# A change to a kernel

A Trainium2 kernel in raw Bass. Each change is traced through the code before it is run; then its result is given, and at the end why.

## The inputs

From the reference program:

~~~python
kernel_name = 'mk_sandwich_d1_jaxref_r4_e679bc'
_drawn_inputs = setup_inputs
def setup_inputs(seed: int=0):
    np.random.seed(seed)
    _w = jnp.asarray
    def _L0_attn_setup():
        import jax, jax.numpy as jnp
        import numpy as np
        HIDDEN = 512
        N_HEADS = 16
        HEAD_DIM = HIDDEN // N_HEADS
        BATCH = 2
        SEQ = 512
        key = jax.random.key(seed)
        ks = jax.random.split(key, 9)
        std = HIDDEN ** (-0.5)
        inp = {'hidden_states': jax.random.normal(ks[0], (BATCH, SEQ, HIDDEN), dtype=jnp.float32), 'q_w': jax.random.normal(ks[1], (HIDDEN, HIDDEN), dtype=jnp.float32) * std, 'k_w': jax.random.normal(ks[2], (HIDDEN, HIDDEN), dtype=jnp.float32) * std, 'v_w': jax.random.normal(ks[3], (HIDDEN, HIDDEN), dtype=jnp.float32) * std, 'o_w': jax.random.normal(ks[4], (HIDDEN, HIDDEN), dtype=jnp.float32) * std, 'q_b': jnp.zeros((HIDDEN,), dtype=jnp.float32), 'k_b': jnp.zeros((HIDDEN,), dtype=jnp.float32), 'v_b': jnp.zeros((HIDDEN,), dtype=jnp.float32), 'o_b': jnp.zeros((HIDDEN,), dtype=jnp.float32)}
        return inp
    _L0_attn_in = _L0_attn_setup()
    def _L0_ffn_setup():
        import jax, jax.numpy as jnp
        import numpy as np
        HIDDEN = 512
        INTER = 2048
        BATCH, LOCAL_SEQ = (2, 1024)
        key = jax.random.key(seed)
        k1, k2, k3 = jax.random.split(key, 3)
        h_shard = jax.random.normal(k1, (BATCH, LOCAL_SEQ, HIDDEN), dtype=jnp.float32)
        w_gate_up = jax.random.normal(k2, (2 * INTER, HIDDEN), dtype=jnp.float32) * 0.02
        w_down = jax.random.normal(k3, (HIDDEN, INTER), dtype=jnp.float32) * 0.02
        return {'h_shard': h_shard, 'w_gate_up': w_gate_up, 'w_down': w_down}
    _L0_ffn_in = _L0_ffn_setup()
    _d = {'L0_attn_hidden_states': _L0_attn_in['hidden_states'], 'L0_attn_q_w': _L0_attn_in['q_w'], 'L0_attn_k_w': _L0_attn_in['k_w'], 'L0_attn_v_w': _L0_attn_in['v_w'], 'L0_attn_o_w': _L0_attn_in['o_w'], 'L0_attn_q_b': _L0_attn_in['q_b'], 'L0_attn_k_b': _L0_attn_in['k_b'], 'L0_attn_v_b': _L0_attn_in['v_b'], 'L0_attn_o_b': _L0_attn_in['o_b'], 'L0_ffn_w_gate_up': _L0_ffn_in['w_gate_up'], 'L0_ffn_w_down': _L0_ffn_in['w_down']}
    _x0 = _d['L0_attn_hidden_states']
    _d['L0_attn_hidden_states'] = jax.random.normal(jax.random.fold_in(jax.random.key(seed), 1), (2, 1024, 512), dtype=_x0.dtype)
    del _x0
    return _d
def setup_inputs(seed=0):
    import zlib
    import numpy as np
    out = dict(_drawn_inputs(seed))
    spreads = {'L0_attn_q_b': (0.0, 0.1),
     'L0_attn_k_b': (0.0, 0.1),
     'L0_attn_v_b': (0.0, 0.1),
     'L0_attn_o_b': (0.0, 0.1)}
    factors = {}
    for name, (base, spread) in spreads.items():
        noise = np.random.default_rng([zlib.crc32(name.encode()), seed]).standard_normal(out[name].shape)
        drawn = base * np.exp(spread * noise) if base else spread * noise
        out[name] = jnp.asarray(drawn.astype(out[name].dtype))
    for name, factor in factors.items():
        out[name] = (out[name] * factor).astype(out[name].dtype)
    return out
~~~

## The kernel

This version passes the check below. Parts that the changes do not touch are left out, as marked.

~~~python
import concourse.bass as bass
from concourse import mybir
from contextlib import ExitStack
import numpy as np
F32 = mybir.dt.float32
F32R = mybir.dt.float32r
BF16 = mybir.dt.bfloat16
ALU = mybir.AluOpType
ACT = mybir.ActivationFunctionType
AX = mybir.AxisListType
P = 128
BATCH, SEQ, HID = 2, 1024, 512
HEADS, HD = 16, 32
INTER = 2048
KT = HID // P
TT = SEQ // P
CH = 512
NCH = SEQ // CH
UNITS = HEADS // 2
QK_ROWS = 3 * HD
ROWS = QK_ROWS + 2
SCALE = float(1.0 / np.sqrt(np.float32(HD)))
MASKED = -1.0e30
EPS = 1e-5
RING = 4
X_SLOTS = 6
DMA = 16
CHUNKS = INTER // P
BLK = 512
BLOCKS = BATCH * SEQ // BLK
BT = BLK // P
GU = 2 * P
STEPS = [(c, kt, max(0, kt * P - c * CH)) for c in range(NCH) for kt in range((c + 1) * CH // P)]
NST = len(STEPS)
CHUNK_END = [max(j for j, s in enumerate(STEPS) if s[0] == c) for c in range(NCH)]
MAXES = [(h, t, 1) for h in range(2) for t in range(TT // 2)] + [(h, t, 2) for h in range(2) for t in range(TT // 2, TT)]
MAX_OFF = [sum(m[2] for m in MAXES[:n]) for n in range(len(MAXES))]
BANKS_MAX = sum(m[2] for m in MAXES)
EARLY = TT
PROJECT_STEP = 6
STAGE_STEP = max(j for j, st in enumerate(STEPS) if st[0] == 0 or st[1] < TT // 2)
DONE = (2, 4, 6, 8, 8, 8, 9, 11, 13, 15, 16, 16)
BEFORE = DONE[PROJECT_STEP]
COPY_STEP = 8
AT_NORM = 4
SPLIT_K = 2
STACK_DMAS = 2 * 6
ALL_UNITS = BATCH * UNITS
LAG_X = 2
AHEAD_X = 6
PROJECT_AFTER = {TT - 1: ((0, 0),), TT: ((0, 1),), 2 * TT - 3: ((1, 0),)}
START, _v = [], 0
for _t in range(2 * TT):
    START.append(("X", _t))
    for _p in PROJECT_AFTER.get(_t, ()):
        START.append(("P", _p))
        START += [("pad", _p)] * _p[0]
    if _t >= AHEAD_X - 1 and _t not in PROJECT_AFTER and _v < TT:
        START.append(("V", _v))
        _v += 1
assert _v == TT
PER_UNIT = BANKS_MAX + 2 + NCH
OFF_PROJ = MAX_OFF[BEFORE]
AHEAD_V = 3
LAG_T = (2, 3)
FIRST_CHUNKS = (("O", 2), ("O", 5))
MID = [("V", t) for t in range(AHEAD_V)]
END = []
for _seq, _lag in ((MID, LAG_T[0]), (END, LAG_T[1])):
    for _t in range(TT + _lag):
        if _t < TT:
            _seq.append(("O", _t))
        if _seq is MID and _t + AHEAD_V < TT:
            _seq.append(("V", _t + AHEAD_V))
        if _t >= _lag:
            _seq.append(("T", _t - _lag))
assert (2 * PER_UNIT) % RING == 0
def use_body(g):
    start = len(START) + (PER_UNIT - 2 if g >= 0 else 0)
    return start + max(g, 0) * PER_UNIT + (len(MID) if g >= UNITS else 0) - (2 if g == ALL_UNITS - 1 else 0)
USE_MID = use_body(UNITS - 1) + PER_UNIT
USE_END = use_body(ALL_UNITS - 1)
USES = USE_END + len(END)
def use_max_rows(g):
    return use_body(g) + BANKS_MAX + (2 if 0 <= g < ALL_UNITS - 2 else 0)
def use_of_p(g, c):
    return START.index(("P", (g, c)))
def use_of_xt(e):
    return START.index(("X", e))
def use_of(kind, b, t):
    if kind == "V" and b == 0:
        return START.index(("V", t))
    if kind == "V" or b == 0:
        return USE_MID + MID.index((kind, t))
    return USE_END + END.index((kind, t))
NORMS = 3 * BATCH * TT
ROOTS = 2 * TT + BATCH * (TT + 1)
def at(const, per, i):
    return const if i is None else i * per + const
def build(nc, x, qk_w, v_w, o_w, v_b, o_b, gu_w, dn_w, x1_dram, out):
    ctx = ExitStack()
    with ctx:
        def sb(stack, name, shape, dt=F32):
            return stack.enter_context(nc.sbuf_tensor(name, shape, dt))
        def sem(name):
            return ctx.enter_context(nc.semaphore(name))
        xt_hi = sb(ctx, "xt_hi", [P, BATCH, KT, SEQ], F32R)
        xt_lo = sb(ctx, "xt_lo", [P, BATCH, KT, SEQ], F32R)
        ident = sb(ctx, "ident", [P, P])
        ident_bf = sb(ctx, "ident_bf", [P, P], BF16)
        mask_q = sb(ctx, "mask_q", [P, P], BF16)
        mask_k = sb(ctx, "mask_k", [P, P], BF16)
        ones = sb(ctx, "ones", [P, HD])
        eps = sb(ctx, "eps", [P, 1])
        unused = sb(ctx, "unused", [P, 1])
        stats = sb(ctx, "stats", [P, BT, 6])
        mv = sb(ctx, "mv", [P, BT, 2])
        std = sb(ctx, "std", [P, BT])
        rstd = sb(ctx, "rstd", [P, BT])
        x_in = sb(ctx, "x_in", [P, X_SLOTS, HID])
        start = ExitStack()
        with start:
            vo_raw = sb(start, "vo_raw", [P, 2, KT, HID])
        att = ExitStack()
        with att:
            q_stack = sb(att, "q_stack", [P, 2, 2, SEQ], F32R)
            k_stack = sb(att, "k_stack", [P, 2, 2, SEQ], F32R)
            st_hi = sb(att, "st_hi", [P, NCH, CH], F32R)
            st_lo = sb(att, "st_lo", [P, NCH, CH], F32R)
            qk_raw = sb(att, "qk_raw", [P, 2, KT * P + 1])
            qk_hi = sb(att, "qk_hi", [P, 2, KT, P], F32R)
            qk_lo = sb(att, "qk_lo", [P, 2, KT, P], F32R)
            vw_hi = sb(att, "vw_hi", [P, KT, HID], F32R)
            vw_lo = sb(att, "vw_lo", [P, KT, HID], F32R)
            v = sb(att, "v", [P, TT, HID])
            v_pair = sb(att, "v_pair", [P, 2, TT, 2 * HD])
            attn = sb(att, "attn", [P, KT, SEQ])
            outs_sums = sb(att, "outs_sums", [P, 2, CH])
            v_bias = sb(att, "v_bias", [P, HID])
            m_full = sb(att, "m_full", [P, TT, 2])
            m_cols = sb(att, "m_cols", [P, TT, P // HD, HD], F32R)
            ow_hi = sb(att, "ow_hi", [P, KT, HID], F32R)
            ow_lo = sb(att, "ow_lo", [P, KT, HID], F32R)
            o_bias = sb(att, "o_bias", [P, HID])
            probs = sb(att, "probs", [P, 2, 2, CH])
        y, x1 = probs[:, 0], probs[:, 1]
        outs, sums = outs_sums[:, 0], outs_sums[:, 1]
# ... lines 148 to 162 left out
        ps = ctx.enter_context(nc.psum_tensor("ps", [P, 8, CH], F32))
        ps_cols = ps.rearrange("p b c -> p (b c)")
        ST_BANK, ACC_BANK = RING, RING + 2
        G_BANK, U_BANK = 4, 6
# ... lines 167 to 179 left out
        bank_full = sem("bank_full")
        bank_free = sem("bank_free")
        late_full = sem("late_full")
        late_free = sem("late_free")
# ... lines 184 to 220 left out
        def _(sp):
            sp.dma_start(v_bias[:, :], v_b.partition_broadcast(P)).then_inc(consts_loaded, DMA)
            sp.dma_start(o_bias[:, :], o_b.partition_broadcast(P)).then_inc(consts_loaded, DMA)
            def load_x(n):
                before = n - X_SLOTS
                if before >= 4 * TT:
                    sp.wait_ge(out_ready, before - 4 * TT + 1)
                elif before >= 2 * TT:
                    sp.wait_ge(x1_ready, before - 2 * TT + 1)
                elif before >= 0:
                    sp.wait_ge(xn_ready, before + 1)
                e = n % (2 * TT)
                src = x1_dram if n >= 4 * TT else x
                sp.dma_start(x_in[:, n % X_SLOTS, :], src[e * P:(e + 1) * P, :]).then_inc(x_loaded[n % X_SLOTS], DMA)
            def load_qk(g, i=None):
                if g >= 2:
                    sp.wait_ge(bank_free, at(use_body(g - 2) - PER_UNIT + 1, 2 * PER_UNIT, i))
                u = g % UNITS
                src = qk_w[u] if i is None else qk_w[bass.ds(i * 2 + u, 1)].rearrange("a p n -> (a p) n")
                sp.dma_start(qk_raw[:, g % 2, :], src).then_inc(qk_loaded[g % 2], DMA)
            def load_stack(g, c, i=None):
                s = g % 2
                cols = slice(c * CH, (c + 1) * CH)
                for h in range(2):
                    q, k = slice(h * HD, (h + 1) * HD), slice((2 + h) * HD, (3 + h) * HD)
                    for stack, rows, part in ((q_stack, q, (st_hi, st_lo, st_hi)), (k_stack, k, (st_hi, st_hi, st_lo))):
                        for n, src in enumerate(part):
                            sp.dma_start(stack[n * HD:(n + 1) * HD, s, h, cols].bitcast(F32), src[rows, c, :].bitcast(F32)).then_inc(stack_loaded[s][c], DMA)
            def body(g, i=None):
                if g + 2 < ALL_UNITS:
                    load_qk(g + 2, i)
                if g + 1 < ALL_UNITS:
                    sp.wait_ge(late_free, at(g + 1, 2, i))
                    load_stack(g + 1, 1, i)
                if g + 2 < ALL_UNITS:
                    sp.wait_ge(bank_free, at(use_body(g) + OFF_PROJ + 1, 2 * PER_UNIT, i))
                    load_stack(g + 2, 0, i)
            def residual(b, extra):
                for t in range(X_SLOTS):
                    load_x((2 + b) * TT + t)
                for t in range(TT):
                    e = b * TT + t
                    sp.wait_ge(x1_ready, e + 1)
                    sp.dma_start(x1_dram[e * P:(e + 1) * P, :], x1[:, e % 2, :]).then_inc(x1_stored[e % 2], DMA)
                    if t + X_SLOTS < TT:
                        load_x((2 + b) * TT + t + X_SLOTS)
                    extra(t)
# ... lines 268 to 276 left out
            sp.wait_ge(vo_split, 1)
            sp.wait_ge(bank_free, use_of_p(0, 0) + 1)
            load_stack(0, 0)
            for n in range(TT + X_SLOTS, 2 * TT):
                load_x(n)
            sp.wait_ge(bank_free, use_of_p(0, 1) + 1)
            load_stack(0, 1)
            sp.wait_ge(vo_split, 2)
            sp.wait_ge(bank_free, use_of_p(1, 0) + 1)
            load_stack(1, 0)
            for b in range(BATCH):
# ... lines 288 to 294 left out
            def of_turn(w, c, i):
                return w[c] if i is None else w[bass.ds(i * 2 + c, 1)].rearrange("a p n -> (a p) n")
            def load_gu(n, c, i=None):
                if n >= 2:
                    sp.wait_ge(gu_split, at(n - 1, 2, i))
                sp.dma_start(gu_raw[:, n % 2], of_turn(gu_w, c, i)).then_inc(gu_loaded[n % 2], DMA)
            def load_dn(n, c, i=None):
                if n >= 2:
                    sp.wait_ge(dn_split, at(n - 1, 2, i))
                sp.dma_start(dn_raw[:, n % 2], of_turn(dn_w, c, i)).then_inc(dn_loaded[n % 2], DMA)
# ... lines 305 to 307 left out
            def first_weights(t):
                for n in range(2):
                    if t == 2:
                        load_dn(n, n)
                    elif t == 5:
                        load_gu(2 + n, 2 + n)
# ... lines 314 to 316 left out
            def finish(blk):
                for t in range(BT):
                    load_x(2 * BATCH * TT + blk * BT + t)
                for t in range(BT):
                    e = blk * BT + t
                    sp.wait_ge(out_ready, e + 1)
                    sp.dma_start(out[e * P:(e + 1) * P, :], out_t[:, e % 2, :]).then_inc(out_stored[e % 2], DMA)
# ... lines 324 to 340 left out
        def _(pool):
# ... lines 342 to 346 left out
            nc.gpsimd.memset(m_cols[:, :, :, :].bitcast(F32), 0.0).then_inc(pool_hi, 1)
            pool.wait_ge(pool_hi, 6)
            nc.gpsimd.affine_select(out=ident[:, :], in_=ident[:, :], compare_op=ALU.not_equal, fill=1.0,
                                    base=0, pattern=[[-1, P]], channel_multiplier=1).then_inc(pool_hi, 1)
            nc.gpsimd.affine_select(out=mask_q[:, :], in_=mask_q[:, :], compare_op=ALU.is_ge, fill=MASKED,
                                    base=0, pattern=[[-1, P]], channel_multiplier=1).then_inc(pool_hi, 1)
            nc.gpsimd.affine_select(out=mask_k[:, :], in_=mask_k[:, :], compare_op=ALU.is_ge, fill=MASKED,
                                    base=0, pattern=[[1, P]], channel_multiplier=-1).then_inc(pool_hi, 1)
            pool.wait_ge(pool_hi, 9)
            nc.gpsimd.tensor_copy(ident_bf[:, :], ident[:, :]).then_inc(consts_made, 1)
            pool.wait_ge(consts_made, 1)
            nc.gpsimd.memset(k_stack[QK_ROWS:ROWS, :, :, :].bitcast(F32), 1.0).then_inc(consts_made, 1)
            pool.wait_ge(consts_made, 2)
            made = [9]
            def split(hi, lo, raw, done):
                nc.gpsimd.tensor_copy(hi, raw).then_inc(pool_hi, 1)
                made[0] += 1
                pool.wait_ge(pool_hi, made[0])
                nc.gpsimd.tensor_tensor(lo, raw, hi.bitcast(F32), ALU.subtract).then_inc(done, 1)
            def qk_rest(g, i=None):
                pool.wait_ge(qk_hi_done, at(g + 1, 2, i))
                nc.gpsimd.tensor_tensor(qk_lo[:, g % 2], qk_raw[:, g % 2, 0:KT * P], qk_hi[:, g % 2].bitcast(F32),
                                        ALU.subtract).then_inc(qk_split, 1)
            def pair_values(g, i=None):
                if g >= 2:
                    pool.wait_ge(p_used, at(NST * (g - 1), 2 * NST, i))
                u = g % UNITS
                cols = bass.ds(i * (4 * HD) + u * 2 * HD, 2 * HD) if i is not None else slice(u * 2 * HD, (u + 1) * 2 * HD)
                nc.gpsimd.tensor_copy(v_pair[:, g % 2], v[:, :, cols]).then_inc(v_paired, 1)
            def gu_rest(n, i=None):
                s = n % 2
                pool.wait_ge(gu_hi_done, at(n + 1, 2, i))
                nc.gpsimd.tensor_tensor(gu_lo[:, s], gu_raw[:, s], gu_hi[:, s].bitcast(F32), ALU.subtract).then_inc(gu_split, 1)
            def dn_rest(n, i=None):
                s = n % 2
                pool.wait_ge(dn_hi_done, at(n + 1, 2, i))
                nc.gpsimd.tensor_tensor(dn_lo[:, s], dn_raw[:, s], dn_hi[:, s].bitcast(F32), ALU.subtract).then_inc(dn_split, 1)
            for n, (hi, lo) in enumerate(((vw_hi, vw_lo), (ow_hi, ow_lo))):
                pool.wait_ge(vo_hi_done, n + 1)
                nc.gpsimd.tensor_tensor(lo[:, :, :], vo_raw[:, n], hi[:, :, :].bitcast(F32), ALU.subtract).then_inc(vo_split, 1)
                if n == 0:
                    qk_rest(0)
                    qk_rest(1)
            for b in range(BATCH):
                g0 = b * UNITS
                if b == 0:
                    pool.wait_ge(bank_free, use_of("V", b, TT - 1) + 1)
                    pair_values(g0)
                with pool.Fori(0, UNITS // 2 - 1) as i:
                    for s in range(2):
                        qk_rest(g0 + s + 2, i)
                        pair_values(g0 + s + 1, i)
                for u in (UNITS - 2, UNITS - 1):
                    if b + 1 < BATCH:
                        qk_rest(g0 + u + 2)
                    if u == UNITS - 2:
                        pair_values(g0 + UNITS - 1)
                pool.wait_ge(late_full, g0 + UNITS - 1)
                for k in range(KT - 1):
                    pool.wait_ge(normalised, NCH * (g0 + 2 * k + 2))
                    split(xt_hi[:, b, k, :], xt_lo[:, b, k, :], attn[:, k, :], attn_split)
                if b + 1 == BATCH:
                    gu_rest(0)
                for t in range(TT):
                    e = b * TT + t
                    n = 2 * TT + e
                    pool.wait_ge(x_loaded[n % X_SLOTS], DMA * (n // X_SLOTS + 1))
                    pool.wait_ge(y_ready, e + 1)
                    if e >= 2:
                        pool.wait_ge(x1_stored[e % 2], DMA * (e // 2))
                        pool.wait_ge(xn_ready, 2 * TT + e - 1)
                    nc.gpsimd.tensor_tensor(x1[:, e % 2, :], x_in[:, n % X_SLOTS, :], y[:, e % 2, :], ALU.add).then_inc(x1_ready, 1)
                    if b + 1 < BATCH and t == TT - 2:
                        pool.wait_ge(bank_free, use_of("V", b + 1, TT - 1) + 1)
                        pair_values(g0 + UNITS)
                    if b + 1 == BATCH and t == 2:
                        gu_rest(1)
                    if b + 1 == BATCH and t == 5:
                        dn_rest(0)
            with pool.Fori(0, BLOCKS * CHUNKS // 2 - 1) as i:
                for s in range(2):
                    gu_rest(s + 2, i)
                    dn_rest(s + 1, i)
            dn_rest(BLOCKS * CHUNKS - 1)
        @block.scalar
        def _(act):
            def root(norms, slot, tiles=1):
                act.wait_ge(var_ready, norms)
                nc.scalar.activation(std[:, slot:slot + tiles], mv[:, slot:slot + tiles, 1], ACT.Sqrt, bias=eps[:, :]).then_inc(std_ready, 1)
            def hi_of_xt(b, t, use):
                act.wait_ge(bank_full, use + 1)
                nc.scalar.activation(xt_hi[:, b, :, t * P:(t + 1) * P], ps[:, use % RING].rearrange("p (k c) -> p k c", k=KT),
                                     ACT.Copy).then_inc(xt_hi_ready, 1)
            def hi_of_proj(g, c, use, i=None):
                if use is None:
                    act.wait_ge(late_full, at(g, 2, i))
                else:
                    act.wait_ge(bank_full, at(use + 1, 2 * PER_UNIT, i))
                bank = ACC_BANK if use is None else use % RING
                if g >= 1:
                    act.wait_ge(stack_loaded[(g - 1) % 2][c], at(DMA * STACK_DMAS * ((g - 1) // 2 + 1), DMA * STACK_DMAS, i))
                nc.scalar.activation(st_hi[:, c, :], ps[:, bank], ACT.Identity, bias=qk_raw[:, g % 2, KT * P:]).then_inc(st_hi_ready, 1)
            def hi_of_vo(n, hi):
                act.wait_ge(vo_loaded[n], DMA)
                nc.scalar.activation(hi[:, :, :], vo_raw[:, n], ACT.Copy).then_inc(vo_hi_done, 1)
            def hi_of_qk(g, i=None):
                s = g % 2
                act.wait_ge(qk_loaded[s], at(DMA * (g // 2 + 1), DMA, i))
                nc.scalar.activation(qk_hi[:, s].rearrange("p k n -> p (k n)"), qk_raw[:, s, 0:KT * P], ACT.Copy).then_inc(qk_hi_done, 1)
            def exps(g, j, i=None):
                c, kt, off = STEPS[j]
                for h in range(2):
                    act.wait_ge(score_full, at(2 * NST * g + 2 * j + h + 1, 4 * NST, i))
                    if g * NST + j >= 2 and h == 0:
                        act.wait_ge(p_used, at(NST * g + j - 1, 2 * NST, i))
                    nc.scalar.activation(probs[:, j % 2, h, 0:CH - off], ps[:, ST_BANK + h, 0:CH - off], ACT.Exp,
                                         scale=SCALE).then_inc(p_ready, 1)
            def copy_acc(g, c, i=None):
                act.wait_ge(p_used, at(NST * g + CHUNK_END[c] + 1, 2 * NST, i))
                if g and c == 0:
                    act.wait_ge(normalised, at(NCH * g, 2 * NCH, i))
                rows = slice(c * 2 * HD, (c + 1) * 2 * HD)
                nc.scalar.activation(outs[rows, :], ps[0:2 * HD, ACC_BANK + c], ACT.Copy).then_inc(acc_read, 1)
                nc.scalar.activation(sums[rows, :], ps[2 * HD:4 * HD, ACC_BANK + c], ACT.Copy).then_inc(acc_read, 1)
            def hi_of_attn(b, c):
                g = (b + 1) * UNITS - 1
                act.wait_ge(late_full, g)
                act.wait_ge(normalised, NCH * g + c + 1)
                cols = slice(c * CH, (c + 1) * CH)
                nc.scalar.activation(xt_hi[:, b, KT - 1, cols], attn[:, KT - 1, cols], ACT.Copy).then_inc(attn_hi_ready, 1)
            def max_rows(g, use, i=None):
                for c in range(NCH):
                    act.wait_ge(bank_full, at(use + c + 1, 2 * PER_UNIT, i))
                    nc.scalar.activation(q_stack[QK_ROWS:ROWS, g % 2, 0, c * CH:(c + 1) * CH], ps[0:2, (use + c) % RING], ACT.Copy).then_inc(m_rows0, 1)
            def body(g, i=None):
                use = use_body(g)
                projected = g + 2 < ALL_UNITS
                for j in range(NST if g >= 0 else 0):
                    exps(g, j, i)
                    if projected and j == 1:
                        hi_of_qk(g + 2, i)
                    if projected and j == STAGE_STEP:
                        hi_of_proj(g + 2, 0, use + OFF_PROJ, i)
                    if j == (COPY_STEP if g < ALL_UNITS - 1 else CHUNK_END[0] + 2):
                        copy_acc(g, 0, i)
                    if g == ALL_UNITS - 1 and j == NST - 2:
                        hi_of_attn(g // UNITS, 0)
                if g >= 0:
                    copy_acc(g, 1, i)
                if g + 1 < ALL_UNITS:
# ... lines 497 to 499 left out
            def residual(b, extra):
                lag = LAG_T[b]
                for t in range(TT + lag):
                    if t >= lag:
                        hi_of_xt(b, t - lag, use_of("T", b, t - lag))
                    if t <= TT:
                        slots = range(0 if t < TT else 1, 2 if t else 1)
                        root((2 + 2 * b) * TT + min(2 * t + 1, 2 * TT), slots[0], len(slots))
                    extra(t)
# ... lines 509 to 525 left out
            def hi_of_gu(n, i=None):
                s = n % 2
                act.wait_ge(gu_loaded[s], at(DMA * (n // 2 + 1), DMA, i))
                if n >= 2:
                    act.wait_ge(gu_full, at(2 * n - 2, 4, i))
                nc.scalar.activation(gu_hi[:, s], gu_raw[:, s], ACT.Copy).then_inc(gu_hi_done, 1)
            def hi_of_dn(n, i=None):
                s = n % 2
                act.wait_ge(dn_loaded[s], at(DMA * (n // 2 + 1), DMA, i))
                if n >= 2:
                    act.wait_ge(down_done, at(n - 1, 2, i))
                nc.scalar.activation(dn_hi[:, s], dn_raw[:, s], ACT.Copy).then_inc(dn_hi_done, 1)
            def silus(n, i=None):
                s = n % 2
                act.wait_ge(gu_full, at(2 * n + 1, 4, i))
                if n >= 2:
                    act.wait_ge(h_ready, at(n - 1, 2, i))
                nc.scalar.activation(silu[:, s, :], ps[:, G_BANK + s], ACT.Silu).then_inc(silu_ready, 1)
            def first_chunks(t):
                if t == 2:
                    hi_of_gu(1)
                elif t == 5:
                    hi_of_dn(0)
                elif TT <= t < TT + 2:
                    silus(t - TT)
            for b in range(BATCH):
                g0 = b * UNITS
                for s in range(2) if b else ():
                    act.wait_ge(x1_stored[s], DMA * b * TT // 2)
                nc.scalar.activation(unused[:, :], eps[:, :], ACT.Exp)
                with act.Fori(0, UNITS // 2 - 1) as i:
                    for s in range(2):
                        body(g0 + s, i)
                body(g0 + UNITS - 2)
                body(g0 + UNITS - 1)
                for c in range(NCH - 1 if b + 1 == BATCH else 0, NCH):
                    hi_of_attn(b, c)
                if b + 1 == BATCH:
                    hi_of_gu(0)
                residual(b, first_chunks if b + 1 == BATCH else lambda t: None)
            def chunk(n, i=None):
                if n >= 2:
                    silus(n, i)
                if n < BLOCKS * CHUNKS - 2:
                    hi_of_gu(n + 2, i)
                if n < BLOCKS * CHUNKS - 1:
                    hi_of_dn(n + 1, i)
# ... lines 573 to 585 left out
        def _(vec):
            n_dve = [0]
            def step(ins):
                n_dve[0] += 1
                ins.then_inc(dve, 1)
                vec.wait_ge(dve, n_dve[0])
            def moments(src, slot):
                step(nc.vector.bn_stats(stats[:, slot, :], src))
                nc.vector.bn_aggr(mv[:, slot, :], stats[:, slot, :]).then_inc(var_ready, 1)
            def centred(dst, src, slot):
                return nc.vector.tensor_scalar(dst, src, mv[:, slot, 0:1], rstd[:, slot:slot + 1], ALU.subtract, ALU.mult)
            def normed(dst, src, n, slot):
                vec.wait_ge(std_ready, n + 1)
                step(nc.vector.reciprocal(rstd[:, slot:slot + 1], std[:, slot:slot + 1]))
                return centred(dst, src, slot)
            tiles_lo = [0]
            def lo_of_xt(b, t, use):
                tiles_lo[0] += 1
                vec.wait_ge(xt_hi_ready, tiles_lo[0])
                cols = slice(t * P, (t + 1) * P)
                nc.vector.tensor_tensor(xt_lo[:, b, :, cols], ps[:, use % RING].rearrange("p (k c) -> p k c", k=KT),
                                        xt_hi[:, b, :, cols].bitcast(F32), ALU.subtract).then_inc(bank_free, 1)
            def lo_of_proj(g, c, use, i=None, banks=2):
                vec.wait_ge(st_hi_ready, at(NCH * g + c + 1, 2 * NCH, i))
                bank, free = (ACC_BANK, late_free) if use is None else (use % RING, bank_free)
                nc.vector.scalar_tensor_tensor(st_lo[:, c, :], ps[:, bank], qk_raw[:, g % 2, KT * P:], st_hi[:, c, :].bitcast(F32),
                                               ALU.add, ALU.subtract).then_inc(free, banks)
            def values(b, t):
                use = use_of("V", b, t)
                vec.wait_ge(bank_full, use + 1)
                if b and t == 0:
                    vec.wait_ge(v_paired, b * UNITS)
                nc.vector.tensor_tensor(v[:, t, :], ps[:, use % RING], v_bias[:, :], ALU.add).then_inc(bank_free, 1)
            def maxima(tiles, use, i=None):
                for n in tiles:
                    h, t, banks = MAXES[n]
                    first = use + MAX_OFF[n]
                    vec.wait_ge(bank_full, at(first + banks, 2 * PER_UNIT, i))
                    scores = ps_cols[:, first % RING * CH:first % RING * CH + (t + 1) * P]
                    nc.vector.reduce_max(m_full[:, t, h:h + 1], scores, AX.X).then_inc(bank_free, banks)
            def negated(g, use, i=None):
                vec.wait_ge(bank_free, at(use, 2 * PER_UNIT, i))
                nc.vector.tensor_scalar(m_cols[:, :, 0:2, 0], m_full[:, :, :], -1.0, None, ALU.mult).then_inc(dve_unit, 1)
                vec.wait_ge(dve_unit, at(g + 1, 2, i))
                nc.vector.scalar_tensor_tensor(m_cols[:, :, 0:2, 1], m_full[:, :, :], -1.0, m_cols[:, :, 0:2, 0].bitcast(F32),
                                               ALU.mult, ALU.subtract).then_inc(m_ready, 1)
            def max_rows(g, use, i=None):
                for c in range(NCH):
                    vec.wait_ge(bank_full, at(use + c + 1, 2 * PER_UNIT, i))
                    vec.wait_ge(m_rows0, at(NCH * g + c + 1, 2 * NCH, i))
                    nc.vector.tensor_copy(q_stack[QK_ROWS:ROWS, g % 2, 1, c * CH:(c + 1) * CH], ps[HD:HD + 2, (use + c) % RING]).then_inc(bank_free, 1)
            def normalise(g, i=None):
                vec.wait_ge(acc_read, at(2 * NCH * (g + 1), 4 * NCH, i))
                nc.vector.reciprocal(sums[:, :], sums[:, :]).then_inc(inverted, 1)
                vec.wait_ge(inverted, at(g + 1, 2, i))
                rows = slice((g % 2) * 2 * HD, (g % 2 + 1) * 2 * HD)
                k = g % UNITS // 2
                for c in range(NCH):
                    part = slice(c * 2 * HD, (c + 1) * 2 * HD)
                    dst = attn[rows, k, c * CH:(c + 1) * CH] if i is None else \
                        attn[rows, bass.ds(i + k, 1), c * CH:(c + 1) * CH].rearrange("p a c -> p (a c)")
                    nc.vector.tensor_tensor(dst, outs[part, :], sums[part, :], ALU.mult).then_inc(normalised, 1)
            def normalise_last(g, c):
                vec.wait_ge(acc_read, 2 * (NCH * g + c + 1))
                part, cols = slice(c * 2 * HD, (c + 1) * 2 * HD), slice(c * CH, (c + 1) * CH)
                step(nc.vector.reciprocal(sums[part, :], sums[part, :]))
                nc.vector.tensor_tensor(attn[(g % 2) * 2 * HD:(g % 2 + 1) * 2 * HD, KT - 1, cols], outs[part, :], sums[part, :], ALU.mult).then_inc(normalised, 1)
            def lo_of_attn(b, c):
                vec.wait_ge(attn_hi_ready, NCH * b + c + 1)
                cols = slice(c * CH, (c + 1) * CH)
                nc.vector.tensor_tensor(xt_lo[:, b, KT - 1, cols], attn[:, KT - 1, cols], xt_hi[:, b, KT - 1, cols].bitcast(F32),
                                        ALU.subtract).then_inc(attn_last_split, 1)
            def body(g, i=None, before=True):
                use = use_body(g)
                projected = g + 2 < ALL_UNITS
                maxima(range(AT_NORM), use, i)
                if before:
                    normalise(g - 1, i)
                maxima(range(AT_NORM, BEFORE), use, i)
                if projected and g >= 0:
                    lo_of_proj(g + 2, 0, use + OFF_PROJ, i)
                late = use_max_rows(g) - BANKS_MAX
                maxima(range(BEFORE, len(MAXES)), late, i)
                negated(g + 1, use_max_rows(g), i)
                max_rows(g + 1, use_max_rows(g), i)
                if projected:
                    lo_of_proj(g + 2, 1, None, i, banks=1)
            def hidden(n, i=None):
                s = n % 2
                vec.wait_ge(silu_ready, at(n + 1, 2, i))
                vec.wait_ge(gu_full, at(2 * n + 2, 4, i))
                nc.vector.tensor_tensor(h32[:, s, :], ps[:, U_BANK + s], silu[:, s, :], ALU.mult).then_inc(h_part, 1)
                vec.wait_ge(h_part, at(2 * n + 1, 4, i))
                if n >= 2:
                    vec.wait_ge(down_done, at(n - 1, 2, i))
                nc.vector.tensor_copy(h_hi[:, s, :], h32[:, s, :]).then_inc(h_part, 1)
                vec.wait_ge(h_part, at(2 * n + 2, 4, i))
                nc.vector.tensor_tensor(h_lo[:, s, :], h32[:, s, :], h_hi[:, s, :].bitcast(F32), ALU.subtract).then_inc(h_ready, 1)
            def residual(b):
                lag = LAG_T[b]
                for t in range(AHEAD_V if b + 1 < BATCH else 0):
                    values(b + 1, t)
                for t in range(TT + lag):
                    e, e1 = b * TT + t, b * TT + t - 1
                    first, second = t < TT, 1 <= t <= TT
                    if first:
                        use = use_of("O", b, t)
                        vec.wait_ge(bank_full, use + 1)
                        nc.vector.tensor_tensor(y[:, e % 2, :], ps[:, use % RING], o_bias[:, :], ALU.add).then_inc(bank_free, 1)
                        if b + 1 < BATCH and t + AHEAD_V < TT:
                            values(b + 1, t + AHEAD_V)
                    if t >= lag:
                        lo_of_xt(b, t - lag, use_of("T", b, t - lag))
                    if second:
                        vec.wait_ge(x1_ready, e1 + 1)
                        nc.vector.bn_stats(stats[:, 1, :], x1[:, e1 % 2, :]).then_inc(dve, 1)
                        n_dve[0] += 1
                        second_stats = n_dve[0]
                    if first:
                        vec.wait_ge(bank_free, use + 1)
                        nc.vector.bn_stats(stats[:, 0, :], y[:, e % 2, :]).then_inc(dve, 1)
                        n_dve[0] += 1
                    if second:
                        vec.wait_ge(dve, second_stats)
                        nc.vector.bn_aggr(mv[:, 1, :], stats[:, 1, :]).then_inc(var_ready, 1)
                    if first:
                        vec.wait_ge(dve, n_dve[0])
                        nc.vector.bn_aggr(mv[:, 0, :], stats[:, 0, :]).then_inc(var_ready, 1)
                    if t <= TT:
                        slots = slice(0 if first else 1, 2 if second else 1)
                        vec.wait_ge(std_ready, 2 * TT + b * (TT + 1) + t + 1)
                        step(nc.vector.reciprocal(rstd[:, slots], std[:, slots]))
                    if first:
                        centred(y[:, e % 2, :], y[:, e % 2, :], 0).then_inc(y_ready, 1)
                    if second:
                        centred(xn[:, e1 % 2, :], x1[:, e1 % 2, :], 1).then_inc(xn_ready, 1)
                    if b + 1 == BATCH and t > TT:
                        hidden(t - TT - 1)
            vec.wait_ge(consts_loaded, 2 * DMA)
            n = 0
            for e in range(2 * TT + LAG_X):
                if e < 2 * TT:
                    vec.wait_ge(x_loaded[e % X_SLOTS], DMA * (e // X_SLOTS + 1))
                    moments(x_in[:, e % X_SLOTS, :], e % 2)
                if 1 <= e <= 2 * TT:
                    d = e - 1
                    normed(xn[:, d % 2, :], x_in[:, d % X_SLOTS, :], d, d % 2).then_inc(xn_ready, 1)
                while e >= LAG_X and n < len(START):
                    kind, t = START[n]
                    n += 1
                    if kind == "X":
                        lo_of_xt(t // TT, t % TT, use_of_xt(t))
                        if t < 2 * TT - 1:
                            break
                    if kind == "V":
                        values(0, t)
                    if kind == "P":
                        lo_of_proj(*t, use_of_p(*t), banks=1 + t[0])
            body(-1, before=False)
            for b in range(BATCH):
                g0 = b * UNITS
                if b:
                    vec.wait_ge(attn_split, (KT - 1) * b)
                body(g0, before=False)
                turns = UNITS // 2 - 1 - b
                with vec.Fori(0, turns) as i:
                    for s in range(2):
                        body(g0 + 1 + s, i)
                for g in range(g0 + 1 + 2 * turns, min(g0 + UNITS, ALL_UNITS - 1)):
                    body(g)
                if b + 1 < BATCH:
                    normalise(g0 + UNITS - 1)
                else:
                    normalise(ALL_UNITS - 2)
                for c in range(NCH):
                    if b + 1 == BATCH:
                        normalise_last(ALL_UNITS - 1, c)
                    lo_of_attn(b, c)
                residual(b)
            def finish(blk):
                final = blk + 1 == BLOCKS
                if not final:
                    vec.wait_ge(down_done, CHUNKS * (blk + 1))
                    for t in range(BT):
                        nc.vector.tensor_copy(acc[:, t, :], ps[:, t]).then_inc(acc_out, 1)
                    vec.wait_ge(acc_out, BT * (blk + 1))
                src = ps if final else acc
                for t in range(BT):
                    if final:
# ... lines 775 to 797 left out
        def _(pe):
            def three(dst, hi, lo, r_hi, r_lo, start, stop):
                nc.tensor.matmul(dst, hi, r_hi, start=start, stop=False)
                nc.tensor.matmul(dst, hi, r_lo, start=False, stop=False)
                return nc.tensor.matmul(dst, lo, r_hi, start=False, stop=stop)
            def ring(use, i=None):
                if use >= RING:
                    pe.wait_ge(bank_free, at(use - RING + 1, 2 * PER_UNIT, i))
                return ps[:, use % RING]
            def transpose_x(n, use):
                pe.wait_ge(xn_ready, n + 1)
                bank = ring(use)
                for k in range(KT):
                    last = nc.tensor.transpose(bank[:, k * P:(k + 1) * P], xn[:, n % 2, k * P:(k + 1) * P], ident[:, :])
                last.then_inc(bank_full, 1)
            def tokens_by_weights(b, t, hi, lo, use):
                bank = ring(use)
                cols = slice(t * P, (t + 1) * P)
                for k in range(KT):
                    last = three(bank, xt_hi[:, b, k, cols], xt_lo[:, b, k, cols], hi[:, k, :], lo[:, k, :], k == 0, k == KT - 1)
                last.then_inc(bank_full, 1)
            def project(g, b, c, use, i=None, ks=range(KT), banks=2):
                s = g % 2
                if c == 0:
                    pe.wait_ge(qk_split, at(g + 1, 2, i))
                if use is None:
                    if ks[0] == 0 and g >= 2:
                        pe.wait_ge(acc_read, at(2 * NCH * (g - 2) + 2, 4 * NCH, i))
                    bank, full, banks = ps[:, ACC_BANK], late_full, 1
                else:
                    bank, full = ring(use, i), bank_full
                cols = slice(c * CH, (c + 1) * CH)
# ... lines 830 to 834 left out
            def first_pass(g, n, use, i=None):
                s = g % 2
                if n in (0, EARLY):
                    pe.wait_ge(stack_loaded[s][0 if n == 0 else 1], at(DMA * STACK_DMAS * (g // 2 + 1), DMA * STACK_DMAS, i))
                h, t, banks = MAXES[n]
                ring(use + banks - 1, i)
# ... lines 841 to 849 left out
            def transpose_maxima(g, use, i=None):
                pe.wait_ge(m_ready, at(g + 1, 2, i))
                for c in range(NCH):
                    bank = ring(use + c, i)
                    for t in range(CH // P):
                        cols = m_cols[:, c * CH // P + t].rearrange("p h n -> p (h n)").bitcast(F32)
                        last = nc.tensor.transpose(bank[:, t * P:(t + 1) * P], cols, ident[:, :])
                    last.then_inc(bank_full, 1)
            def scores(g, j, i=None):
                s = g % 2
                c, kt, off = STEPS[j]
                if kt == 0:
                    pe.wait_ge(bank_free, at(use_body(g) - NCH + c + 1, 2 * PER_UNIT, i))
                diagonal = kt * P >= c * CH
                n = 2 * (NST * g + j)
                for h in range(2):
# ... lines 866 to 872 left out
                    last.then_inc(score_full, 1)
            def values(g, j, i=None):
                s = g % 2
                c, kt, off = STEPS[j]
                if kt == 0 and g >= 1:
                    pe.wait_ge(acc_read, at(2 * (NCH * (g - 1) + c + 1), 4 * NCH, i))
                if j == 0 and g + 1 < ALL_UNITS:
                    pe.wait_ge(late_free, at(g + 1, 2, i))
                pe.wait_ge(p_ready, at(2 * (NST * g + j) + 2, 4 * NST, i))
                for n in range(4):
                    lhs = v_pair[:, s, kt, n * HD:(n + 1) * HD] if n < 2 else ones[:, :]
                    last = nc.tensor.matmul(ps[n * HD:(n + 1) * HD, ACC_BANK + c, off:CH], lhs, probs[:, j % 2, n % 2, 0:CH - off],
                                            start=kt == 0, stop=j == CHUNK_END[c])
                last.then_inc(p_used, 1)
            def body(g, i=None):
# ... lines 888 to 895 left out
                for j in range(NST):
                    if g >= 0 and 0 < j < NST - 1:
                        scores(g, j + 1, i)
                    while ahead and n < DONE[j]:
                        first_pass(g + 1, n, use + late + MAX_OFF[n], i)
                        n += 1
                    if projected and g >= 0 and j == PROJECT_STEP:
                        project(g + 2, batch, 0, use + OFF_PROJ, i)
                        late = 2
                    if g >= 0 and j == 0:
                        scores(g, 1, i)
                    if g >= 0:
                        values(g, j, i)
                if projected:
                    project(g + 2, batch, 1, None, i, range(0, SPLIT_K))
# ... lines 911 to 914 left out
            def residual(b, order, extra):
                for n, (kind, t) in enumerate(order):
                    if kind == "V":
                        tokens_by_weights(b + 1, t, vw_hi, vw_lo, use_of("V", b + 1, t))
                    elif kind == "O":
                        if t == 0:
                            pe.wait_ge(attn_split, (KT - 1) * (b + 1))
                        if t % (TT // NCH) == 0:
                            pe.wait_ge(attn_last_split, NCH * b + t // (TT // NCH) + 1)
                        tokens_by_weights(b, t, ow_hi, ow_lo, use_of("O", b, t))
                    else:
                        transpose_x(2 * TT + b * TT + t, use_of("T", b, t))
                    extra(kind, t)
            def gate_and_up(blk, n, i=None):
                s = n % 2
                b, cols = blk * BLK // SEQ, slice(blk * BLK % SEQ, blk * BLK % SEQ + BLK)
                pe.wait_ge(gu_split, at(n + 1, 2, i))
                if n >= 2:
                    pe.wait_ge(h_ready, at(n - 1, 2, i))
                for part, bank in enumerate((G_BANK, U_BANK)):
                    for k in range(KT):
                        w = slice(k * GU + part * P, k * GU + (part + 1) * P)
                        last = three(ps[:, bank + s], gu_hi[:, s, w], gu_lo[:, s, w], xt_hi[:, b, k, cols], xt_lo[:, b, k, cols], k == 0, k == KT - 1)
                    last.then_inc(gu_full, 1)
            def down(blk, n, first, final, i=None):
# ... lines 940 to 942 left out
                for t in range(BT):
                    if first and blk:
                        pe.wait_ge(acc_out, BT * (blk - 1) + t + 1)
                    cols = slice(t * P, (t + 1) * P)
# ... lines 947 to 951 left out
            def first_chunks(kind, t):
                if (kind, t) in FIRST_CHUNKS:
                    pe.wait_ge(acc_read, 2 * NCH * ALL_UNITS)
                    gate_and_up(0, FIRST_CHUNKS.index((kind, t)))
            pe.wait_ge(consts_made, 1)
            for kind, t in START:
                if kind == "X":
                    transpose_x(t, use_of_xt(t))
                elif kind == "V":
                    if t == 0:
                        pe.wait_ge(vo_split, 1)
                    pe.wait_ge(bank_free, use_of_xt(t) + 1)
                    tokens_by_weights(0, t, vw_hi, vw_lo, use_of("V", 0, t))
                elif kind == "P":
                    pe.wait_ge(bank_free, use_of_xt(TT - 1) + 1)
                    project(t[0], 0, t[1], use_of_p(*t), banks=1 + t[0])
            pe.wait_ge(consts_made, 2)
            body(-1)
            pe.wait_ge(vo_split, 2)
            for b in range(BATCH):
                g0 = b * UNITS
                with pe.Fori(0, UNITS // 2 - 1) as i:
                    for s in range(2):
                        body(g0 + s, i)
                body(g0 + UNITS - 2)
                body(g0 + UNITS - 1)
                if b + 1 < BATCH:
                    residual(b, MID, lambda kind, t: None)
                else:
                    residual(b, END, first_chunks)
            pe.wait_ge(bank_free, USES)
            for blk in range(BLOCKS):
                n0 = blk * CHUNKS
# ... lines 985 to 994 left out
def kernel(**inputs):
# ... lines 996 to 1017 left out
    args = [nc.dram_tensor(k, v.shape, _mybir.dt.from_np(v.dtype), kind="ExternalInput").ap() for k, v in arrays.items()]
    x1 = nc.dram_tensor("x1_dram", (BATCH * SEQ, HID), _mybir.dt.float32, kind="Internal").ap()
    out = nc.dram_tensor("out", (BATCH * SEQ, HID), _mybir.dt.float32, kind="ExternalOutput").ap()
# ... lines 1021 to 1024 left out
~~~

## The check

Each version is built for the chip and then run in the instruction-level simulator with its race detector on. The run must end, and the outputs must be finite and agree with the reference within bounds. A version can fail by a data race, a semaphore race, a deadlock, NaN or inf, wrong values, a read of memory that it has not written, or a refusal by the build. The simulator fills memory that was never written with NaN and refuses most reads of bytes that still belong to an earlier tile.

## Change 1, to the kernel above

~~~diff
--- before.py
+++ after.py
@@ -61,19 +61,19 @@
 assert _v == TT
 PER_UNIT = BANKS_MAX + 2 + NCH
 OFF_PROJ = MAX_OFF[BEFORE]
-AHEAD_V = 3
+V_STEPS = (-1, -1, 0, 2, 4, 6, 8, 9)
 LAG_T = (2, 3)
 FIRST_CHUNKS = (("O", 2), ("O", 5))
-MID = [("V", t) for t in range(AHEAD_V)]
+MID = [("V", t) for t, _s in enumerate(V_STEPS) if _s < 0]
 END = []
 for _seq, _lag in ((MID, LAG_T[0]), (END, LAG_T[1])):
     for _t in range(TT + _lag):
         if _t < TT:
             _seq.append(("O", _t))
-        if _seq is MID and _t + AHEAD_V < TT:
-            _seq.append(("V", _t + AHEAD_V))
         if _t >= _lag:
             _seq.append(("T", _t - _lag))
+        if _seq is MID and _t in V_STEPS:
+            _seq.append(("V", V_STEPS.index(_t)))
 assert (2 * PER_UNIT) % RING == 0
 def use_body(g):
     start = len(START) + (PER_UNIT - 2 if g >= 0 else 0)
@@ -683,7 +683,7 @@
                 nc.vector.tensor_tensor(h_lo[:, s, :], h32[:, s, :], h_hi[:, s, :].bitcast(F32), ALU.subtract).then_inc(h_ready, 1)
             def residual(b):
                 lag = LAG_T[b]
-                for t in range(AHEAD_V if b + 1 < BATCH else 0):
+                for t in range(V_STEPS.count(-1) if b + 1 < BATCH else 0):
                     values(b + 1, t)
                 for t in range(TT + lag):
                     e, e1 = b * TT + t, b * TT + t - 1
@@ -692,10 +692,10 @@
                         use = use_of("O", b, t)
                         vec.wait_ge(bank_full, use + 1)
                         nc.vector.tensor_tensor(y[:, e % 2, :], ps[:, use % RING], o_bias[:, :], ALU.add).then_inc(bank_free, 1)
-                        if b + 1 < BATCH and t + AHEAD_V < TT:
-                            values(b + 1, t + AHEAD_V)
                     if t >= lag:
                         lo_of_xt(b, t - lag, use_of("T", b, t - lag))
+                    if b + 1 < BATCH and t in V_STEPS:
+                        values(b + 1, V_STEPS.index(t))
                     if second:
                         vec.wait_ge(x1_ready, e1 + 1)
                         nc.vector.bn_stats(stats[:, 1, :], x1[:, e1 % 2, :]).then_inc(dve, 1)
~~~

### Trace

1. The diff, hunk by hunk.
 - Constants: `AHEAD_V = 3` becomes `V_STEPS = (-1, -1, 0, 2, 4, 6, 8, 9)`. `MID` starts with V tiles of negative step. Inside the loop V moves after T, placed by `V_STEPS.index(_t)`. This alters `use_of`, so it touches the ring banks of MID uses and the thresholds on `bank_full` and `bank_free`.
 - Vector `residual`, prologue: `values(b + 1, t)` runs `V_STEPS.count(-1)` = 2 times instead of 3.
 - Vector `residual`, loop: `values` moves from after the O evacuation to after `lo_of_xt`, under `t in V_STEPS`. It touches `v[:, t, :]`, the ring banks and `bank_free`.

2. The new MID by hand, with TT = 8 and lag 2, so steps 0 to 9. The indices are: V0 0, V1 1, O0 2, V2 3, O1 4, O2 5, T0 6, V3 7, O3 8, T1 9, O4 10, T2 11, V4 12, O5 13, T3 14, O6 15, T4 16, V5 17, O7 18, T5 19, T6 20, V6 21, T7 22, V7 23. That is 24 entries. The old form also had 3 × 8 = 24, so `use_body` for later units keeps its values. Each of V0 to V7 occurs once. `END` never gets a V, because `_seq is MID` guards it.

3. Does the vector engine release banks in the order in which PE fills them? PE walks `MID` in order. Vector does `values` 0 and 1, then per step O, `lo_of_xt` and V. Step 0 gives O0, V2; step 2 gives O2, T0, V3; step 8 gives T6, V6; step 9 gives T7, V7. The orders agree. Each adds 1 to `bank_free`, and `ring` waits for `use - RING + 1`, the release of the previous tenant. For O4 (index 10) that is index 6, T0, whose `lo_of_xt` runs after scalar's `xt_hi_ready`. Bank reuse is closed by that line.

4. Does `y` still complete before its statistics? `vec.wait_ge(bank_free, use + 1)` counts uses up to and including O(t). All earlier increments belong to earlier uses, and VectorE's queue is strict FIFO, as the Trainium skill's TensorE page states. The step-0 V2 increment comes after O0's, so the count cannot be met by V2 in place of O0. A threshold of `use + 1` needs exactly all uses up to O(t). This closes.

5. Is `v` overwritten while the pool still reads it? The first write is V0, in `values(1, 0)`, after `vec.wait_ge(v_paired, b * UNITS)`, that is 8. Pool has by then made `pair_values` for units 0 to 7. V1 to V7 follow V0 on the same engine. No new hazard there. The V matmuls read `xt_hi[:, 1]` and `xt_lo[:, 1]`, while T tiles in this residual write batch 0. These are disjoint.

6. Who else uses the place of V7? The unchanged pool code does, with b = 0 at t = TT - 2 = 6: `pool.wait_ge(bank_free, use_of("V", b + 1, TT - 1) + 1)` and then `pair_values(g0 + UNITS)`. `use_of("V", 1, 7)` is now USE_MID + 23, so the threshold is USE_MID + 24, every use of MID. In the old order V7 followed O4 at step 4, and its release depended only on early tiles. The question is whether all of MID can be released while the pool stands at t = 6.

7. Pool state at that wait. It has issued x1 adds for e = 0 to 6, so `x1_ready` can reach 7. The add for e = 7 is in pool iteration t = 7, behind the wait in program order.

8. Vector first trips. Step 0: O0, V2, then statistics of y0, and `y_ready` 1. Step 1: O1, then `x1_ready` ≥ 1, which the pool supplies at t = 0. Middle trip, step 4: O4, T2, V4, then `x1_ready` ≥ 4 for e1 = 3, met. PE's T2 (index 11) needs `xn_ready` for e = 2, produced at vector step 3 after O3 and T1 (indices 8 and 9), both earlier on PE. No cycle there.

9. Step 6 releases O6, T4, V5 and waits for `x1_ready` ≥ 6, met. Step 7 releases O7, T5 and waits for `x1_ready` ≥ 7, met by the pool's e = 6 add; it ends with `y_ready` 8 and xn for e = 6. PE can then do T6 (20) and V6 (21).

10. Vector step 8: `first` is false. `lo_of_xt` for T6 and `values` for V6 bring `bank_free` to USE_MID + 22. Then `second` is true with e1 = 7, and `vec.wait_ge(x1_ready, e1 + 1)` asks for 8. Only the pool's add for e = 7 supplies that, and it is behind the pool's wait for USE_MID + 24.

11. Can the two missing increments come from elsewhere? They are T7 and V7. T7's transpose needs `xn_ready` for e = 7, written at the end of vector step 8. V7 is behind T7 on PE and at vector step 9. The printed `bank_free` increments are all vector instructions (`lo_of_xt`, `lo_of_proj`, `values`, `maxima`, `max_rows`, the O evacuation), and the next ones come after step 9. So pool waits on vector steps 9, and vector step 8 waits on pool's next iteration. The cycle is closed.

12. The other engines cannot break it. Scalar's step 8 root waits `var_ready` 32, which needs vector step 8's second `bn_aggr`. SP waits on `x1_ready` 8 to store e = 7. Both only wait.

13. The left-out parts of `body`, `project`, `scores` and `first_pass` belong to PE, and none of them decides this cycle; the instructions in it are printed.

14. Weighing: steps 3 to 5 leave no race ahead of the cycle. The stale placement of the pool's wait at t = 6 against V7 at step 9 makes a circular wait independent of timing. The forecast is a deadlock in the residual of batch 0, with `bank_free` at USE_MID + 22 and `x1_ready` at 7.

Verdict before the run: it deadlocks (chance of passing: 2 in 100).

### Result

The version deadlocked.

~~~text
DeadlockException: Deadlock detected!
simulate(): machine quiescent with 13 timeline(s) still parked — deadlock:
  Core 0: DVE waits for PL, PL waits for DVE.
  The program has branches, so an instruction said to be still to come may never run.
  Core 0: DVE is stuck at I-3207 (BNStats, kernel.py:701): x1_ready (Sem110) is 7 and must be >= 8. PL I-857 (TensorTensor, kernel.py:418) would add 1, but comes 4 instructions after I-851, where PL is stuck; 8 more instructions would add to it.
  Core 0: PL is stuck at I-851 (EventSemaphore, just before kernel.py:375): bank_free (Sem122) is 300 and must be >= 302. DVE I-3215 (TensorTensor, kernel.py:606) would add 1, but comes 4 instructions after I-3207, where DVE is stuck;
~~~

## Trying a fix

Steps 10 and 11 found this: `x1_ready` 7 of 8 is the vector wait for e1 = 7, and `bank_free` 300 of 302 is the pool's wait at `t == TT - 2`, USE_MID being 278. The pool's wait must follow its add for e = 7.

~~~diff
--- before.py
+++ after.py
@@ -417,5 +417,5 @@
                         pool.wait_ge(xn_ready, 2 * TT + e - 1)
                     nc.gpsimd.tensor_tensor(x1[:, e % 2, :], x_in[:, n % X_SLOTS, :], y[:, e % 2, :], ALU.add).then_inc(x1_ready, 1)
-                    if b + 1 < BATCH and t == TT - 2:
+                    if b + 1 < BATCH and t == TT - 1:
                         pool.wait_ge(bank_free, use_of("V", b + 1, TT - 1) + 1)
                         pair_values(g0 + UNITS)
~~~

The add for e = 7 now precedes the wait. It needs `y_ready` 8 and `xn_ready` 22, both from vector step 7 or earlier, so vector steps 8 and 9 can release T7 and V7. The threshold still covers all of `v`, and `v_paired` keeps its count and order. The remaining risk is a left-out user of `v_paired` that needs unit 8 earlier, or a second fault hidden by the deadlock; neither looks likely. Chance of passing: 93 in 100.

The patched version passed the check.

The passing run confirms that the cycle is gone in the simulator; the patched version was not run on a chip. It cures the fault: the eighth add to `x1_ready` no longer stands behind the wait on `bank_free`, and the new `MID` order stays whole. `pair_values(g0 + UNITS)` now follows the last add of the residual. The forecast named a left-out user of `v_paired` only as a risk, and the run reported no fault there.

## Why change 1 failed

The rule comes from the code: each engine's stream stops at its own wait, so an increment that the awaited engine needs before it can satisfy that wait must not stand behind it. Before the change V7 followed O4 at index 14 of `MID`, so the threshold was USE_MID + 15, reached without the e = 7 add. A chip would be harmed too, since the Trainium skill's page on debugging hangs lists unsatisfiable semaphore waits as a cause (not run).

The trace in hindsight. The forecast of a deadlock was right, and its two counts are those that the simulator printed. Step 6 found the stale Pool wait, and steps 10 and 11 closed the cycle.

Step 13 is false in "belong to PE": Scalar's `body` also has omitted lines, under its `if g + 1 < ALL_UNITS:`. They do not touch the cycle, because the stuck Pool and Vector instructions are in printed code.

The patched version passed with the new `MID` order unchanged, which supports steps 3 to 5 in the simulator.

To carry over. When a change moves a producer later in a shared order, recompute every wait on other engines whose threshold is derived from its position, and check what those engines still owe behind that wait, even where their lines are outside the diff.
